# A change to a kernel

A Trainium2 kernel in raw Bass. Each change is traced through the code before it is run; then its result is given, and at the end why.

## The inputs

From the reference program:

~~~python
kernel_name = 'mk_flamingo_gated_d2_seqx_r8_1b9f37'
~~~

The reference program's inputs, by name, type and shape:

~~~text
x: float32 [16, 128, 256]
ctx_1024: float32 [16, 128, 128]
mask_BxS2_bf1: bool [16, 128]
g_xattn: float32 [2]
g_ffn: float32 [2]
L0_xattn_Wq: float32 [256, 2048]
L0_xattn_Wk: float32 [128, 2048]
L0_xattn_Wv: float32 [128, 2048]
L0_xattn_Wo: float32 [2048, 256]
L0_xattn_gq: float32 [128]
L0_xattn_gk: float32 [128]
L0_ffn_gate_W_packed: int32 [2048, 128]
L0_ffn_gate_scales: float32 [2048, 8]
L0_ffn_up_W_packed: int32 [2048, 128]
L0_ffn_up_scales: float32 [2048, 8]
L0_ffn_down_W_packed: int32 [256, 1024]
L0_ffn_down_scales: float32 [256, 64]
L1_xattn_Wq: float32 [256, 2048]
L1_xattn_Wk: float32 [128, 1024]
L1_xattn_Wv: float32 [128, 1024]
L1_xattn_Wo: float32 [2048, 256]
L1_ffn_W_router: float32 [8, 256]
L1_ffn_W_sgate: float32 [1, 256]
L1_ffn_Ws_gate_up: float32 [256, 1408]
L1_ffn_Ws_down: float32 [704, 256]
L1_ffn_We_gate_up: float32 [8, 256, 352]
L1_ffn_We_down: float32 [8, 176, 256]
~~~

## The kernel

This version passes the check below. Parts that the changes do not touch are left out, as marked.

~~~python
from contextlib import ExitStack
import concourse.bass as bass
from concourse import mybir
F32 = mybir.dt.float32
F32R = mybir.dt.float32r
I32 = mybir.dt.int32
U8 = mybir.dt.uint8
F8 = mybir.dt.float8e3
ALU = mybir.AluOpType
ACT = mybir.ActivationFunctionType
AX = mybir.AxisListType
P = 128
# ... lines 13 to 15 left out
H = 16
# ... lines 17 to 19 left out
QH = 4
NQ = H // QH
# ... lines 22 to 24 left out
I_SH, I_MOE, E = 704, 176, 8
# ... lines 26 to 59 left out
    def __init__(self, nc, core, name, tiles=None):
        self.nc, self.core = nc, core
# ... lines 62 to 100 left out
class EarlyWeights:
    def __init__(self, nc, core, offset, a):
        def at(name, shape, first):
            return nc.alloc_sbuf_tensor_at(name, shape, F32, offset=offset + 4 * first)
# ... lines 105 to 114 left out
def prepare_second(nc, core, Wq, w, a, early, norm):
    kv, rep = SKV, H // SKV
    nq_t, nk_t, nv_t = KD * H // 4, kv // 4, kv // 4
    with ExitStack() as ctx:
# ... lines 119 to 127 left out
        filled, hi_done, drained, split_done = (sem(n) for n in ("bank_filled", "hi_done", "transposes_drained", "split_done"))
# ... lines 129 to 139 left out
        with nc.Block() as block:
# ... lines 141 to 151 left out
            def _(pe):
                for n, (kind, i) in enumerate(units):
# ... lines 154 to 186 left out
                    last.then_inc(filled, 1)
# ... lines 188 to 194 left out
            def _(act):
                for n, (kind, i) in enumerate(units):
                    act.wait_ge(filled, n + 1)
# ... lines 198 to 219 left out
def quad_order(j):
    text = """
        K0 S1 Kc0 X0 EX0 Sm1 W0 R0 Kq0 K1 K2 W1 Rp0 K3 EX1 Kc1 Kq1 Kc2 Kr0 Kc3 X1 T0 R1 Th0 Kq2 S2 Kr1 Tl0 Kq3
        Q0 C0 Rp1 T1 Q1 Kr2 S3 Qv0 Kr3 Sm2 Ch0 KN0 QT0 Cl0 Th1 Qv1 KH0 Qq0 W2 EX2 Sm3 QTc0 Tl1 Q2 R2 Qr0 EX3 C1
        Rp2 Qq1 QT1 Qv2 Q3 Ch1 R3 Qr1 T2 QTc1 Cl1 Qv3 Qq2 Qr2 KT0 Th2 KH1 Tl2 CT0 KTc0 W3 KH2 KT1 Rp3 QT2 C2 Qq3
        KH3 LNA0 KTc1 E0 QTc2 Ch2 E1 T3 KT2 Th3 KTc2 KT3 KTc3 Qp0 Qp1 Qp2 Cl2 QT3 Tl3 QTc3 LNB0 C3 Qr3 Ch3
        CT1 Cl3 Qp3 CN0 S4 Sm4"""
    only = {"LNA": 2, "LNB": 2, "X": 3, "CT": 2, "CN": NQ - 1, "E": NQ}
    order = []
    for word in text.split():
        name, i = word.rstrip("01234"), int(word[-1])
        if only.get(name, j) == j:
            order.append((name, i % GB, j + i // GB))
    return order
def second_order():
    early = {(0, 0): "LA0", (0, 1): "LA1", (0, 2): "PL0", (0, 3): "E0 E1", (1, 0): "NA0", (1, 1): "NA1", (1, 2): "LB0", (1, 3): "LB1", (2, 0): "LB2",
             (2, 1): "LB3", (2, 2): "X0 X1", (3, 1): "CM0"}
    late = {(0, 0): "RQ1", (0, 1): "RK0 LA2 LA3", (0, 2): "PL1", (0, 3): "SC0", (1, 0): "LM0 SC1", (1, 1): "NA2 NA3 SC2", (1, 2): "NM0 SC3",
            (1, 3): "NB0 NB1", (2, 0): "NB2 NB3", (2, 1): "NX0 NX1", (2, 3): "RT0 RL0", (3, 1): "RS0", (3, 2): "RQ0", (3, 3): "CN0"}
    early_last = {(0, 2): "PL0", (0, 3): "E0 E1", (1, 0): "NA0", (1, 1): "NA3"}
    late_last = {(0, 0): "RQ1", (0, 1): "RK0", (0, 2): "PL1", (0, 3): "SC0", (1, 0): "NA1 NA2 SC1", (1, 1): "NM0 SC2", (1, 2): "NB0 NB1 SC3",
                 (1, 3): "NB2 NB3", (2, 0): "NX0 NX1", (2, 1): "RT0 RL0", (2, 2): "RS0", (2, 3): "RQ0"}
    final = """
        T0 Th0 Tl0 W0 EX1 S2 R1 Rp1 Sm2 C0 Ch0 Cl0 EA2 RQ1
        T1 Th1 Tl1 W1 EX2 S3 R2 Rp2 Sm3 SH0 C1 Ch1 Cl1 EA3 RK0
        T2 Th2 Tl2 PL0 W2 EX3 R3 Rp3 SH1 C2 Ch2 Cl2 SH2 XF0 WB0
        T3 Th3 Tl3 W3 SH3 WB1 C3 Ch3 Cl3 WB2 SH4 XF1 WB3 SH5 PL1 E0 E1"""
    order = []
    def heads(names, i, k):
        group, j = divmod(k + i // GB - 1, NQ)
        if k + i // GB < G * NQ:
            order.extend((group, name, i % GB, j + 1) for name in names.split())
    def project(i, k):
        group, j = divmod(k - 1, NQ)
        if k < G * NQ:
            order.extend((group, name, i, j) for name in ("Q", "Qc"))
    def beside(words, g, routed):
        for word in words.split():
            name, i = word[:-1], int(word[-1])
            if name in ROUTE:
                if routed >= 0:
                    order.append((routed + 1, name, i, NQ - 1))
            elif name in NEXT:
                if g + 1 < G:
                    order.append((g, name, i, NQ - 1))
            elif g:
                order.append((g - 1, name, i, NQ))
    beside("LB0 LB1 LB2 LB3 X0 X1", -1, -1)
    for i in range(GB):
        project(i, 0)
    heads("S Sm EA EX", 0, 0)
    heads("S Sm EA", 1, 0)
    beside("CM0 CN0", -1, -1)
    order.append((0, "SR", 0, NQ - 1))
    heads("R Rp", 0, 0)
    project(0, 1)
    project(1, 1)
    for k in range(G * NQ - 1):
        g, q = divmod(k, NQ)
        routed = g - 1 if q else g - 2
        for i in range(GB):
            ahead, behind = ((early_last, late_last) if g == G - 1 else (early, late))
            heads("T Th Tl", i, k)
            beside(ahead.get((q, i), ""), g, routed)
            if k:
                heads("W", i, k)
            heads("EX", i + 1, k)
            heads("S", i + 2, k)
            heads("R Rp", i + 1, k)
            heads("Sm", i + 2, k)
            heads("C Ch Cl", i, k)
            beside(" ".join(w for w in behind.get((q, i), "").split() if w[:-1] != "SC"), g, routed)
            beside(" ".join(w for w in behind.get((q, i), "").split() if w[:-1] == "SC"), g, g - 2)
            heads("EA", i + 2, k)
            project(*((i + 2, k + 1) if i < 2 else (i - 2, k + 2)))
    for word in final.split():
        name, i = word.rstrip("0123456789"), int(word[-1])
        if name in ROUTE:
            order.append((G - 1, name, i, NQ - 1))
        elif name in ("SH", "XF", "WB", "E"):
            order.append((G - 1, name, i, NQ))
        else:
            heads(name, i, G * NQ - 1)
    return order
# ... lines 304 to 312 stand in the diff
    pre = NQ - 1
# ... lines 314 to 327 stand in the diff
    return {"start": start, "first": first, "body": body, "last": last}
def with_weights(order, behind):
    out = []
    for name, i, j in order:
        out.append((name, i, j))
        for word in behind.get(f"{name}{i}", "").split():
            out.append((word[:-1], int(word[-1]), 0))
    return out
def attention(nc, core, block, layer, w, a, gate_up, norm, norm_after, packed, router):
    L = layer
    ctx_dram = a["ctx_1024"]
    with ExitStack() as ctx:
        def sb(name, shape, dt=F32):
            return ctx.enter_context(nc.sbuf_tensor(f"{name}_a{L}", shape, dt))
        def pair(name, shape):
            return [sb(f"{name}_{p}", shape, F32R) for p in ("hi", "lo")]
        sems = {}
        def sem(name):
            if name not in sems:
                sems[name] = core.sem(f"{name}_a{L}")
            return sems[name]
        q = sb("q", [P, 2, QH, N])
        probs = sb("probs", [P, 2, QH, P])
        pt = pair("pt", [P, QH * P])
        pc = pair("pc", [P, 2, GB, QH, P])
        xt = w["xt"] if L == 1 else pair("xt", [P, KD, N])
        cn = pair("cn", [P, GB, P])
        ctx_raw = sb("ctx_raw", [P, GB, P])
        xn = sb("xn", [P, GB, D])
        nmax = sb("nmax", [P, 2, QH])
        nbias = sb("nbias", [P, 2, QH])
        den = sb("den", [P, 2, QH])
        rden = sb("rden", [P, 2, QH])
        if L == 0:
            q_tok = sb("q_tok", [P, 2, QH * P])
            q_sq = sb("q_sq", [P, 2, QH * P])
            k_raw = sb("k_raw", [P, GB, QH * P])
            k_sq = sb("k_sq", [P, 2, QH * P])
            kt = sb("kt", [P, GB, QH * P])
            ct = pair("ct", [P, GB, P])
            small = sb("small", [P, 6])
            k_ss = sb("k_ss", [P, GB * QH])
            k_r = sb("k_r", [P, GB * QH])
            q_ss = sb("q_ss", [P, GB, QH])
            q_r = sb("q_r", [P, 2, GB, QH])
        else:
            cm = sb("cm", [P, GB, P])
            scores = probs
        out_bank = core.bank[0:2]
        proj_bank, s_bank, t_bank, c_bank = core.bank[2:4], core.bank[4:6], core.bank[6], core.bank[7]
        root = float(P) ** -0.5
        def out_of(b):
            return out_bank[b // 2][:, b % 2 * D:(b % 2 + 1) * D]
        def quads(g, j):
            return g * NQ + j
        def nth(per, m, i):
            return m * per + (i + 1)
        def round_of(name, g, j):
            if name in PROJ:
                return quads(g, j + 1)
            if name in NEXT:
                return g + 1
            if name in ROUTE:
                return max(g - 1, 0)
            if name == "E":
                return g
            if name in WEIGHTS:
                return 0
            return quads(g, j)
        per = {"X": 2, "CT": 2, "K": 4, "Q": 4, "KT": 4, "QT": 4, "NX": 2, "SR": 1, "RT": 1, "RK": 1, "XF": 2, "VT": 4, "VO": 8}
        filled = {n: sem(f"{n.lower()}_filled") for n in per if n not in ROUTE and n != "XF" and (L == 0 or n not in WEIGHTS)}
        released = {"X": sem("x_split"), "CT": sem("ct_split"), "K": sem("k_copied"), "KT": sem("kt_copied"),
                    "Q": sem("q_tok_copied" if L == 0 else "q_copied"), "QT": sem("q_copied")}
        if L == 0:
            released.update({"VT": sem("vt_copied"), "VO": sem("vo_split")})
            orders = orders_of()
            rings = {}
            for part, order in orders.items():
                ring = [s for s in order if s[0] in RING]
                shift = len(ring) % 2 if part == "start" else 0
                rings[part] = ring, {s: (n + shift) % 2 for n, s in enumerate(ring)}
            assert all(len(rings[part][0]) % 2 == 0 and rings[part][0][-2:] == rings["body"][0][-2:] for part in ("first", "body"))
# ... lines 410 to 414 left out
        def walk(emit):
            if L == 0:
                for s in orders["start"]:
                    emit("start", -1, *s)
                for s in orders["first"]:
                    emit("first", 0, *s)
# ... lines 421 to 428 left out
        def bank_of(part, g, name, i, j):
            fill = (DRAINED.get(name, name), i, j)
# ... lines 431 to 434 left out
        def _(sp):
# ... lines 436 to 439 left out
            if L == 0:
# ... lines 441 to 458 left out
                for t in range(2, NQ):
# ... lines 460 to 470 left out
            sp.wait_ge(filled["Q"], 4 * G * NQ)
# ... lines 472 to 476 left out
        def _(pe):
            def bank_free(part, g, step):
# ... lines 479 to 490 left out
                elif part == "first":
# ... lines 492 to 497 left out
            def step(part, g, name, i, j):
# ... lines 499 to 507 left out
                if name == "X":
# ... lines 509 to 512 left out
                elif name == "VT":
# ... lines 514 to 517 left out
                elif name == "VO":
# ... lines 519 to 523 left out
                elif name == "CT":
# ... lines 525 to 530 left out
                elif name == "K":
                    if i % 2 == 0:
                        pe.wait_ge(sem("ct_split"), nth(2, g + (j + 1) // NQ, i // 2))
                    t = (j + 1) % NQ
# ... lines 535 to 538 left out
                elif name == "Q":
                    if i == 0:
                        pe.wait_ge(sem("x_split"), nth(2, g + (j + 1) // NQ, 1))
                        if L == 0:
                            pe.wait_ge(sem("wq_split"), (j + 1) % NQ + 1)
                    h = (j + 1) % NQ * QH + i
                    cols = slice((j + 1) % NQ * QH * P, ((j + 1) % NQ + 1) * QH * P)
                    for k in range(KD if L == 0 else 0):
                        last = three_pass(nc, bank[:, :], [a[:, k, i * P:(i + 1) * P] for a in xt], [a[:, k, cols] for a in w["q"]],
                                          k == 0, k == KD - 1)
                    for k in range(KD if L == 1 else 0):
                        last = three_pass(nc, bank[:, :], [a[:, k, h * P:(h + 1) * P] for a in w["q"]], [a[:, k, :] for a in xt],
                                          k == 0, k == KD - 1)
                elif name == "KT":
                    pe.wait_ge(sem("kh_ready"), nth(4, m, i))
                    for h in range(QH):
                        last = nc.tensor.transpose(bank[:, h * P:(h + 1) * P], k_raw[:, i, h * P:(h + 1) * P], core.ident[:, :])
                elif name == "QT":
                    pe.wait_ge(sem("q_tok_copied"), nth(4, m, i))
                    for h in range(QH):
                        last = nc.tensor.transpose(bank[:, h * P:(h + 1) * P], q_tok[:, i % 2, h * P:(h + 1) * P], core.ident[:, :])
                elif name == "S":
                    if i == 0:
                        pe.wait_ge(sem("q_copied"), nth(4, quads(g, j), 3))
                        if L == 0:
                            pe.wait_ge(sem("kt_copied"), nth(4, quads(g, j), 3))
                    bank = s_bank[i % 2]
                    if L == 1:
                        batch = (g + j // NQ) * GB + i
                        keys = w["ctx_t"][:, bass.ds(batch * P, P)]
                    for h in range(QH):
                        last = nc.tensor.matmul(bank[:, h * P:(h + 1) * P], q[:, j % 2, h, i * P:(i + 1) * P],
                                                kt[:, i, h * P:(h + 1) * P] if L == 0 else keys, start=True, stop=True)
                    last.then_inc(sem("s_filled"), 1)
                    return
                elif name == "T":
                    pe.wait_ge(sem("probs_scaled"), nth(4, m, i))
                    for h in range(QH):
                        last = nc.tensor.transpose(t_bank[:, h * P:(h + 1) * P], probs[:, i % 2, h, :], core.ident[:, :])
                    last.then_inc(sem("t_filled"), 1)
                    return
                elif name == "C":
                    if i == 0 and j == NQ:
                        pe.wait_ge(sem("cn_ready"), g + 2)
                    pe.wait_ge(sem("pt_ready"), nth(4, m, i))
                    pe.wait_ge(sem("pc_ready"), m * 4 + i + credit("pc_ready"))
                    last = three_pass(nc, c_bank[:, :], [a[:, i, :] for a in cn], [a[:, :] for a in pt], True, True)
                    last.then_inc(sem("c_filled"), 1)
                    return
                elif name == "W":
                    if i == 0:
                        pe.wait_ge(sem("pc_ready"), nth(4, m - 1, GB - 1) + credit("pc_ready"))
                    if i == 0 and j == 1:
                        pe.wait_ge(sem("out_read"), 2 * g + credit("out_read"))
                    if L == 0 and i % 2 == 0:
                        pe.wait_ge(sem("vo_split"), (j - 1) * 2 + i // 2 + 1)
                    hh = (j - 1) * QH + i
                    for b in range(GB):
                        last = three_pass(nc, out_of(b), [a[:, (j - 1) % 2, b, i, :] for a in pc], [a[:, hh, :] for a in w["vo"]],
                                          hh == 0 and b % 2 == 0, hh == H - 1 and b % 2 == 1)
                    last.then_inc(sem("w_done"), 1)
                    return
                elif name == "WB":
                    pe.wait_ge(sem("pc_ready"), nth(4, m - 1, i) + credit("pc_ready"))
                    for h in range(QH):
                        last = three_pass(nc, out_of(i), [a[:, (j - 1) % 2, i, h, :] for a in pc], [a[:, H - QH + h, :] for a in w["vo"]],
                                          False, h == QH - 1 and i % 2 == 1)
                    last.then_inc(sem("w_done"), 1)
                    return
                else:
                    return
                last.then_inc(filled[name], 1)
            step.engine = pe
            walk(step)
        @block.scalar
        def _(act):
            def step(part, g, name, i, j):
                m = round_of(name, g, j)
                fill = DRAINED.get(name, name)
                bank = bank_of(part, g, name, i, j)
                if name in ROUTE:
                    router.scalar_step(act, name, m, i, bank)
                elif name == "XF":
                    gate_up.tokens_hi(act, 0, i, bank)
# ... lines 623 to 629 stand in the diff
                elif name == "CT":
                    nc.scalar.activation(flat(ct[0][:, 2 * i:2 * i + 2, :]), bank[:, 0:2 * P], ACT.Copy).then_inc(sem("ct_hi_ready"), 1)
                elif name == "WK":
                    act.wait_ge(sem(f"wk_loaded{i}"), 16)
                    cols = slice(i * QH * P, (i + 1) * QH * P)
                    nc.scalar.activation(w["k"][0][:, cols], w["k_raw"][:, cols], ACT.Copy).then_inc(sem("wk_hi"), 1)
                elif name == "WQ":
# ... lines 637 to 645 stand in the diff
                        nc.scalar.activation(core.gates[:, :], small[:, 0:4], ACT.Tanh).then_inc(sem("gates_made"), 1)
                elif name == "KTc":
                    if part == "start" and i == 0:
                        act.wait_ge(sem("gain_made"), 1)
                    nc.scalar.activation(kt[:, i, :], bank[:, :], ACT.Copy, scale=w["gain"][:, 0:1]).then_inc(sem("kt_copied"), 1)
                elif name == "Qq":
                    act.wait_ge(sem("q_tok_copied"), nth(4, m, i))
                    nc.scalar.activation(q_sq[:, i % 2, :], q_tok[:, i % 2, :], ACT.Square).then_inc(sem("q_squared"), 1)
                elif name == "QTc":
                    nc.scalar.activation(q[:, (j + 1) % 2, :, i * P:(i + 1) * P], bank[:, :].rearrange("p (h t) -> p h t", t=P),
                                         ACT.Copy).then_inc(sem("q_copied"), 1)
                elif name == "Qc":
                    nc.scalar.activation(q[:, (j + 1) % 2, i, :], bank[:, :], ACT.Copy).then_inc(sem("q_copied"), 1)
                elif name == "Kq":
                    act.wait_ge(sem("k_summed"), nth(4, m, i) - 2 + credit("k_summed"))
                    act.wait_ge(sem("k_copied"), nth(4, m, i))
                    nc.scalar.activation(k_sq[:, i % 2, :], k_raw[:, i, :], ACT.Square).then_inc(sem("k_squared"), 1)
                elif name in ("EX", "EA"):
                    act.wait_ge(sem("bias_ready"), nth(4, m, i))
                    for h in range(QH) if L == 0 else range(1) if name == "EA" else range(1, QH):
                        scale = q_r[:, j % 2, i, h:h + 1] if L == 0 else root
                        last = nc.scalar.activation(probs[:, i % 2, h, :], s_bank[i % 2][:, h * P:(h + 1) * P] if L == 0 else scores[:, i % 2, h, :], ACT.Exp,
                                                    bias=nbias[:, i % 2, h:h + 1], scale=scale, accum_out=den[:, i % 2, h:h + 1])
                    if name == "EX":
                        last.then_inc(sem("exp_done"), 1)
                elif name == "Th":
                    act.wait_ge(sem("t_filled"), nth(4, m, i))
                    nc.scalar.activation(pt[0][:, :], t_bank[:, :], ACT.Copy).then_inc(sem("pt_hi_ready"), 1)
                elif name == "Ch":
                    act.wait_ge(sem("c_filled"), nth(4, m, i))
                    nc.scalar.activation(flat(pc[0][:, j % 2, i, :, :]), c_bank[:, :], ACT.Copy).then_inc(sem("pc_hi_ready"), 1)
                elif name == "CN":
                    if L == 0:
                        act.wait_ge(sem("ctx_loaded"), m * 16 + 16)
                        src = ctx_raw
                    else:
                        act.wait_ge(sem("ctx_masked"), m + 1)
                        src = cm
                    nc.scalar.activation(flat(cn[0][:, :, :]), flat(src[:, :, :]), ACT.Copy).then_inc(sem("cn_hi_ready"), 1)
            step.engine = act
            walk(step)
        @block.vector
        def _(dve):
            def step(part, g, name, i, j):
                m = round_of(name, g, j)
                fill = DRAINED.get(name, name)
                bank = bank_of(part, g, name, i, j)
                if name in ROUTE:
                    router.vector_step(dve, name, m, i, bank)
                elif name == "XF":
                    gate_up.tokens_lo(dve, 0, i, bank)
                elif name == "SH":
                    gate_up.weights_lo(dve, i)
                elif name == "LNF":
                    norm_after.statistics(dve, 0)
                elif name == "LNA":
                    if L == 0:
                        dve.wait_ge(core.x_loaded[part != "start"], 16 if part == "start" else 16 * (G - 1))
                    norm.statistics(dve, m)
                elif name == "LNB":
                    norm.normalise(dve, m, xn, sem("xn_ready"))
                elif name == "LA":
                    norm.batch_statistics(m, i)
                elif name == "LM":
                    norm.moments(dve, m)
                elif name == "LB":
                    norm.normalise_batch(dve, m, i, xn, sem("xn_ready"))
                elif name == "X":
                    dve.wait_ge(sem("x_hi_ready"), nth(2, m, i))
                    nc.vector.tensor_tensor(xt[1][:, i, :], bank[:, :], f32(xt[0][:, i, :]), ALU.subtract).then_inc(sem("x_split"), 1)
                elif name == "CT":
                    dve.wait_ge(sem("ct_hi_ready"), nth(2, m, i))
                    hi, lo = (flat(c[:, 2 * i:2 * i + 2, :]) for c in ct)
                    nc.vector.tensor_tensor(lo, bank[:, 0:2 * P], f32(hi), ALU.subtract).then_inc(sem("ct_split"), 1)
                elif name == "WK":
                    dve.wait_ge(sem("wk_hi"), i + 1)
                    cols = slice(i * QH * P, (i + 1) * QH * P)
                    nc.vector.tensor_tensor(w["k"][1][:, cols], w["k_raw"][:, cols], f32(w["k"][0][:, cols]), ALU.subtract).then_inc(sem("wk_split"), 1)
                elif name == "WQ":
# ... lines 725 to 735 stand in the diff
                    dve.wait_ge(filled["K"], nth(4, m, i))
                    nc.vector.tensor_copy(k_raw[:, i, :], bank[:, :]).then_inc(sem("k_copied"), 1)
                elif name == "Kr":
                    dve.wait_ge(sem("k_squared"), nth(4, m, i))
                    nc.vector.tensor_reduce(k_ss[:, i * QH:(i + 1) * QH], k_sq[:, i % 2, :].rearrange("p (h d) -> p h d", d=P), AX.X,
                                            ALU.add).then_inc(sem("k_summed"), 1)
                elif name == "KN":
                    if part == "start":
                        dve.wait_ge(sem("gains_loaded"), 32)
                        nc.vector.scalar_tensor_tensor(out=w["gain"][:, :], in0=small[:, 4:5], scalar=float(P) ** 0.5, in1=small[:, 5:6],
                                                       op0=ALU.mult, op1=ALU.mult).then_inc(sem("gain_made"), 1)
                    dve.wait_ge(sem("k_summed"), nth(4, m, GB - 1) + credit("k_summed"))
                    nc.vector.tensor_scalar(k_ss[:, :], k_ss[:, :], P * EPS, None, ALU.add).then_inc(sem("k_ss_ready"), 1)
                elif name == "Qr":
                    dve.wait_ge(sem("q_squared"), nth(4, m, i))
                    nc.vector.tensor_reduce(q_ss[:, i, :], q_sq[:, i % 2, :].rearrange("p (h d) -> p h d", d=P), AX.X,
                                            ALU.add).then_inc(sem("q_summed"), 1)
                    dve.wait_ge(sem("q_summed"), nth(4, m, i))
                    nc.vector.tensor_scalar(q_ss[:, i, :], q_ss[:, i, :], P * EPS, None, ALU.add).then_inc(sem("q_ss_ready"), 1)
                elif name == "Sm":
                    dve.wait_ge(sem("s_filled"), nth(4, m, i))
                    if L == 0:
                        nc.vector.tensor_reduce(nmax[:, i % 2, :], s_bank[i % 2][:, :].rearrange("p (h s) -> p h s", s=P), AX.X, ALU.max,
                                                negate=True).then_inc(sem("max_ready"), 1)
                    else:
                        batch = (g + j // NQ) * GB + i
                        if m or i > 1:
                            dve.wait_ge(sem("exp_done"), nth(4, m, i) - 2)
                        for h in range(QH):
                            last = nc.vector.tensor_tensor_reduce(scores[:, i % 2, h, :], s_bank[i % 2][:, h * P:(h + 1) * P], w["bias"][:, batch * P:(batch + 1) * P],
                                                                  1.0, -3.0e38, ALU.add, ALU.max, nmax[:, i % 2, h:h + 1])
                        last.then_inc(sem("max_ready"), 1)
                    if L == 0 and i == 0:
                        dve.wait_ge(sem("q_norm_ready"), nth(4, m, QH - 1))
                    dve.wait_ge(sem("max_ready"), nth(4, m, i))
                    if L == 0:
                        last = nc.vector.tensor_tensor(nbias[:, i % 2, :], nmax[:, i % 2, :], q_r[:, j % 2, i, :], ALU.mult)
                    else:
                        last = nc.vector.tensor_scalar(nbias[:, i % 2, :], nmax[:, i % 2, :], -root, None, ALU.mult)
                    last.then_inc(sem("bias_ready"), 1)
                elif name == "R":
                    dve.wait_ge(sem("exp_done"), nth(4, m, i))
                    nc.vector.reciprocal(rden[:, i % 2, :], den[:, i % 2, :]).then_inc(sem("rden_ready"), 1)
                elif name == "Tl":
                    dve.wait_ge(sem("pt_hi_ready"), nth(4, m, i))
                    nc.vector.tensor_tensor(pt[1][:, :], t_bank[:, :], f32(pt[0][:, :]), ALU.subtract).then_inc(sem("pt_ready"), 1)
                elif name == "Cl":
                    dve.wait_ge(sem("pc_hi_ready"), nth(4, m, i))
                    hi, lo = (flat(c[:, j % 2, i, :, :]) for c in pc)
                    nc.vector.tensor_tensor(lo, c_bank[:, :], f32(hi), ALU.subtract).then_inc(sem("pc_ready"), 1)
                elif name == "CM":
                    dve.wait_ge(sem("ctx_loaded"), m * 16 + 16)
                    mask = w["mask_col"][:, bass.ds(m * GB, GB)].unsqueeze(2).to_broadcast([P, GB, P])
                    nc.vector.tensor_tensor(cm[:, :, :], ctx_raw[:, :, :], mask, ALU.mult).then_inc(sem("ctx_masked"), 1)
                elif name == "CN":
                    dve.wait_ge(sem("cn_hi_ready"), m + 1)
                    src = ctx_raw if L == 0 else cm
                    nc.vector.tensor_tensor(flat(cn[1][:, :, :]), flat(src[:, :, :]), f32(flat(cn[0][:, :, :])),
                                            ALU.subtract).then_inc(sem("cn_ready"), 1)
                elif name == "E":
                    dve.wait_ge(sem("w_done"), g * H + (H if L == 0 or g < G - 1 else H - QH + 2 * i + 2))
                    if L == 0:
                        dve.wait_ge(sem("gates_made"), 1)
                    here = flat(core.x[:, bass.ds(g * GB + 2 * i, 2), :])
                    nc.vector.scalar_tensor_tensor(out=here, in0=out_bank[i][:, :], scalar=core.gates[:, L:L + 1], in1=here,
                                                   op0=ALU.mult, op1=ALU.add).then_inc(sem("out_read"), 1)
            for first in ["pc_ready", "out_read"] + (["k_summed"] if L == 0 else []):
                dve.sem_inc(sem(first), credit(first))
            step.engine = dve
            walk(step)
        @block.gpsimd
        def _(pool):
            def step(part, g, name, i, j):
                m = round_of(name, g, j)
                if name in ROUTE:
                    router.gpsimd_step(pool, name, m, i, None)
                elif name == "LNF":
                    norm_after.root(pool, 0)
                elif name in ("LNA", "LM"):
                    norm.root(pool, m)
# ... lines 816 to 841 left out
        return {"weights_used": (sem("w_done"), G * H - QH + GB), "scores_read": (sem("max_ready"), 4 * G * NQ), "probs_read": (sem("pt_ready"), 4 * G * NQ),
                "context_read": (sem("pc_ready"), 4 * G * NQ + credit("pc_ready")), "sums_read": (sem("out_read"), 2 * G + credit("out_read"))}
def flamingo(nc, a, out):
    with ExitStack() as whole:
        core = Core(nc, whole)
# ... lines 847 to 893 left out
class PackedWeights:
    BLOCK = 32
    CODE_BITS = 0xB8 - 256 << 24
    W = 3 * P
# ... lines 898 to 921 left out
class SharedFront:
    def __init__(self, nc, core, router):
        self.nc, self.core, self.router = nc, core, router
# ... lines 925 to 936 left out
        self.filled, self.x_hi_ready, self.released = core.sem("x_filled_f1"), core.sem("x_hi_ready_f1"), core.sem("x_released_f1")
# ... lines 938 to 950 left out
    def transpose_tokens(self, m, k, bank):
        for b in range(GB):
            last = self.nc.tensor.transpose(bank[:, b * P:(b + 1) * P], self.router.pay[:, m * GB + b, k * P:(k + 1) * P], self.core.ident[:, :])
        last.then_inc(self.filled, 1)
    def tokens_hi(self, act, m, k, bank):
        act.wait_ge(self.filled, 2 * m + k + 1)
# ... lines 957 to 970 left out
def feed_forward(nc, core, early, norm, packed):
    NT = NF0 // P
    LAG = 2
    with ExitStack() as ctx:
# ... lines 975 to 991 left out
        codes = nc.alloc_sbuf_tensor_at("codes_dq", [P, 2, 2, packed.W], I32, offset=xt_space + late)
        value = nc.alloc_sbuf_tensor_at("value_dq", [P, 2, 2 * packed.W], F32, offset=xt_space + 4 * G * KD * N + late)
# ... lines 994 to 1000 left out
        ahead = {3: ["LNA 0"], 5: ["LNB 0"], 7: ["X 0", "X 1"]}
        late = {10: ["LNA 0"], 12: ["LNB 0"], 14: ["X 0", "X 1"]}
# ... lines 1003 to 1019 left out
        start = steps("SC 0", "CO 0", "VA 0", "LNB 0", "CO 1", "VA 1", "X 0", "X 1", "DG 0", "DD 0", "CO 2", "DG 1", "DD 1", "VA 2", "CO 3") + group_order(False, True)
        orders = {"start": start, "body": group_order(True, True), "last": group_order(True, False)}
        per = {"X": 2, "DG": NT, "DD": NT}
        filled = {n: sem(f"{n.lower()}_filled") for n in per}
        released = {n: sem(f"{n.lower()}_released") for n in filled}
        rings = {}
        for part, order in orders.items():
# ... lines 1027 to 1043 left out
        with nc.Block() as block:
# ... lines 1045 to 1049 left out
            def _(pe):
# ... lines 1051 to 1058 left out
                def step(part, g, name, i, groups):
# ... lines 1060 to 1062 left out
                    if name == "X":
# ... lines 1064 to 1067 left out
                    elif name == "GU":
                        if i == 0:
                            pe.wait_ge(released["X"], 2 * m + 2)
# ... lines 1071 to 1099 left out
                    last.then_inc(filled[name], 1)
# ... lines 1101 to 1103 left out
            def _(act):
# ... lines 1105 to 1107 left out
                def step(part, g, name, i, groups):
                    m = g + groups
                    bank = misc[rings[part][1][(name, i, groups)]] if name in per else None
                    if name == "X":
                        act.wait_ge(filled[name], nth(2, m, i))
                        nc.scalar.activation(xt_of(0, i, m), bank[:, :], ACT.Copy).then_inc(sem("x_hi_ready"), 1)
                    elif name == "DG":
                        act.wait_ge(filled["DG"], i + 1)
                        nc.scalar.activation(gu[0][:, :, :, i * P:(i + 1) * P], bank[:, :].rearrange("p (s k n) -> p s k n", s=2, k=KD),
                                             ACT.Copy).then_inc(sem("dg_hi_ready"), 1)
                    elif name == "DD":
                        act.wait_ge(filled["DD"], i + 1)
# ... lines 1120 to 1130 left out
            def _(dve):
# ... lines 1132 to 1135 left out
                def step(part, g, name, i, groups):
# ... lines 1137 to 1142 left out
                    elif name == "X":
                        dve.wait_ge(sem("x_hi_ready"), nth(2, m, i))
                        nc.vector.tensor_tensor(xt_of(1, i, m), bank[:, :], f32(xt_of(0, i, m)),
                                                ALU.subtract).then_inc(released["X"], 1)
# ... lines 1147 to 1189 left out
            def _(pool):
                def step(part, g, name, i, groups):
# ... lines 1192 to 1194 left out
                    elif name == "VA":
                        if i == 0:
                            pool.wait_ge(sem("scaled"), 1)
                        if i >= 2:
                            pool.wait_ge(filled["DD"], i - 1)
# ... lines 1200 to 1217 left out
class Router:
    def __init__(self, nc, core, a, offset):
        self.nc, self.core, self.a, self.end = nc, core, a, offset
# ... lines 1221 to 1231 left out
        self.before, self.ones = at("before", [P, P], F32R), at("ones", [P, P], F32R)
# ... lines 1233 to 1252 left out
        self.filled = {n: sem(f"{n.lower()}_filled") for n in ("SR", "NX", "RT", "RK")}
        self.released = {n: sem(f"{n.lower()}_released") for n in ("SR", "NX", "RT", "RK")}
# ... lines 1255 to 1261 left out
    def tensor_step(self, pe, name, m, i, bank):
# ... lines 1263 to 1272 left out
        elif name == "RT":
# ... lines 1274 to 1280 left out
        elif name == "RK":
# ... lines 1282 to 1292 left out
        last.then_inc(self.filled[name], 1)
    def scalar_step(self, act, name, m, i, bank):
        nc = self.nc
        if name == "SR":
            act.wait_ge(self.filled["SR"], 1)
            nc.scalar.activation(flat(self.weights[:, :, :]), bank[:, 0:KD * NF], ACT.Copy).then_inc(self.released["SR"], 1)
        elif name == "NX":
            act.wait_ge(self.filled["NX"], 2 * m + i + 1)
            if m and i == 0:
                act.wait_ge(self.filled["RT"], m)
            nc.scalar.activation(self.tokens[:, i, :], bank[:, :], ACT.Copy).then_inc(self.released["NX"], 1)
        elif name == "RL":
# ... lines 1305 to 1310 left out
    def vector_step(self, dve, name, m, i, bank):
# ... lines 1312 to 1321 left out
        elif name == "RL":
            dve.wait_ge(self.filled["RT"], m + 1)
            nc.vector.tensor_copy(logit[:, :, :], bank[:, 0:64].rearrange("p (b r) -> p b r", r=16)[:, :, 0:NF]).then_inc(self.released["RT"], 1)
            dve.wait_ge(self.released["RT"], m + 1)
            self.chained(dve, nc.vector.tensor_reduce(self.lmax[:, :], logit[:, :, 1:NF], AX.X, ALU.max))
# ... lines 1327 to 1329 left out
        elif name == "RS":
            dve.wait_ge(self.exp_ready, m + 1)
            nc.vector.tensor_reduce(sums[:, :, 0:1], expd[:, :, 1:NF], AX.X, ALU.add)
# ... lines 1333 to 1336 left out
        elif name == "RQ":
# ... lines 1338 to 1346 left out
            else:
                self.chained(dve, nc.vector.tensor_tensor(above[:, :, :, :], above[:, :, :, :], ties[:, :, :, :], ALU.add))
                self.chained(dve, nc.vector.tensor_reduce(rank[:, :, :], above[:, :, :, :], AX.X, ALU.add))
                if m:
                    dve.wait_ge(self.filled["RK"], m)
# ... lines 1352 to 1354 left out
        elif name == "PL" and i == 0:
            if m == 0:
                dve.wait_ge(self.counted, 6)
            dve.wait_ge(self.filled["RK"], m + 1)
            placed = bank[:, 0:GB * E].rearrange("p (b e) -> p b e", e=E)
            nc.vector.tensor_tensor(facts[:, 0, :, :], placed, self.base[:, m:m + 1, :].to_broadcast([P, GB, E]), ALU.add)
            nc.vector.tensor_tensor(self.base[:, m + 1, :], self.base[:, m, :], bank[:, 64:64 + E], ALU.add).then_inc(self.released["RK"], 1)
        elif name == "PL":
            dve.wait_ge(self.released["RK"], m + 1)
# ... lines 1364 to 1366 left out
            self.chained(dve, nc.vector.tensor_reduce(picked[:, :, :, :].rearrange("p r q b -> p (r q b)"),
                                                      prod[:, :, :, :].rearrange("p r q n -> p (r q n)").rearrange("p (x e) -> p x e", e=E), AX.X, ALU.add))
# ... lines 1369 to 1373 left out
    def gpsimd_step(self, pool, name, m, i, bank):
        nc, before, tri, base = self.nc, self.before, self.tri, self.base
        if name == "SR":
# ... lines 1377 to 1379 left out
            for tile, pattern, first, lanes in ((self.pay[:, :, D:D + 1], [[2 * P, B]], 0, 2), (self.facts[:, 2, :, :], [[0, GB], [1, E]], 0, 0),
                                                (base[:, 0, :], [[REGION, E]], 0, 0), (self.lane[:, :], [[0, 1]], 0, 1),
                                                (self.spill[:, :], [[P, 40]], 2 * B * P, 1), (self.number[:, :], [[1, 40]], 0, 0)):
                nc.gpsimd.iota(tile, pattern, base=first, channel_multiplier=lanes, allow_small_or_imprecise_dtypes=True).then_inc(self.counted, 1)
# ... lines 1384 to 1396 left out
def routed_feed_forward(nc, core, block, a, out_dram, gate_up, router, home, attended):
# ... lines 1398 to 1426 left out
    expert_f, first, local, expert_i, row_i = [at(n, router.scratch + 160 * k, [P, 40], t) for k, (n, t) in enumerate(
        (("expert_f", F32), ("first", F32), ("local", F32), ("expert_i", I32), ("row_i", I32)))]
# ... lines 1429 to 1447 left out
    extras = {
        0: ["NB 3 0", "NB 3 1", "NB 3 2", "NB 3 3", "SC 2 0", "SC 2 1", "SC 2 2", "SC 2 3"],
        1: ["X 1 0", "X 1 1", "SD 0", "SD 1", "SD 2"],
        2: ["NX 3 0", "NX 3 1", "SD 3", "SD 4", "SD 5"],
        3: ["RT 3", "SE 0", "SE 1", "RL 3"],
        4: ["RS 3", "RQ 3 0"],
        5: ["RQ 3 1"],
        6: ["RK 3", "SE 2", "SE 3"],
        7: ["PL 3 0", "PL 3 1", "SC 3 0", "SC 3 1", "SC 3 2", "SC 3 3", "SE 4"],
        8: ["TB 0"],
        9: ["X 2 0", "X 2 1", "SE 5"],
# ... lines 1459 to 1489 left out
    for j in range(TILES + 1):
# ... lines 1491 to 1495 left out
        order += steps(f"X {LAST} {j - 8}") if j in (8, 9) else []
# ... lines 1497 to 1500 left out
    filled = {"X": gate_up.filled, "XT": sem("xt_filled"), **router.filled}
    released = {"X": gate_up.released, "XT": sem("xt_released"), **router.released}
    ring = [s for s in order if s[0] in filled]
    def count(step):
        name, arg = step[0], step[1:]
        if name in ("X", "NX"):
# ... lines 1507 to 1510 left out
    def routing_bank(step):
        fill = {"RL": ("RT", *step[1:]), "PL": ("RK", step[1])}.get(step[0], step)
# ... lines 1513 to 1516 left out
    def _(sp):
# ... lines 1518 to 1531 left out
        for j in range(TILES):
# ... lines 1533 to 1537 left out
            if j >= 3:
                sp.wait_ge(filled["XT"], j - 2)
# ... lines 1540 to 1543 left out
        sp.wait_ge(filled["X"], 2 * G)
# ... lines 1545 to 1548 left out
        def store(first, batches):
            sp.dma_start(out_dram[first:first + batches].rearrange("b s d -> s b d"), core.x[:, first:first + batches, :]).then_inc(sem("stored"), 16)
# ... lines 1551 to 1558 left out
    def _(pe):
        def ring_bank(step):
# ... lines 1561 to 1564 left out
            else:
                pe.wait_ge(router.released["RK"], G - 1)
# ... lines 1567 to 1569 left out
        for step in order:
# ... lines 1571 to 1574 left out
            elif name == "X":
                gate_up.transpose_tokens(*arg, bank)
            elif name == "GU":
                s, = arg
                m, i = divmod(s, SLOTS)
                if i == 0:
                    pe.wait_ge(released["X"], 2 * m + 2)
# ... lines 1582 to 1617 left out
            elif name == "XT":
# ... lines 1619 to 1622 left out
                last.then_inc(filled["XT"], 1)
# ... lines 1624 to 1663 left out
    def _(act):
# ... lines 1665 to 1668 left out
        for step in order:
# ... lines 1670 to 1673 left out
            elif name == "X":
# ... lines 1675 to 1700 left out
            elif name == "XT":
                j, = arg
                act.wait_ge(filled["XT"], j + 1)
# ... lines 1704 to 1725 left out
    def _(dve):
# ... lines 1727 to 1733 left out
        def table():
# ... lines 1735 to 1744 left out
            chained(nc.vector.tensor_reduce(st, mine, AX.X, ALU.add))
# ... lines 1746 to 1748 left out
            chained(nc.vector.tensor_reduce(expert_f[:, :], over, AX.X, ALU.add))
            chained(nc.vector.tensor_tensor(over, over, nt.unsqueeze(1).to_broadcast([P, 40, E]), ALU.mult))
            chained(nc.vector.tensor_reduce(first[:, :], over, AX.X, ALU.add))
            chained(nc.vector.tensor_tensor(local[:, :], number[:, :], first[:, :], ALU.subtract))
# ... lines 1753 to 1755 left out
            chained(nc.vector.scalar_tensor_tensor(out=first[:, :], in0=expert_f[:, :], scalar=float(REGION), in1=goal[:, :], op0=ALU.mult, op1=ALU.add))
            nc.vector.tensor_copy(expert_i[:, :], expert_f[:, :])
            nc.vector.scalar_tensor_tensor(out=row_i[:, :], in0=local[:, :], scalar=float(P), in1=first[:, :], op0=ALU.mult,
                                           op1=ALU.add).then_inc(sem("table_ready"), 1)
        for step in order:
# ... lines 1761 to 1766 left out
            elif name == "X":
# ... lines 1768 to 1850 left out
    def _(pool):
        for step in order:
# ... lines 1853 to 1855 left out
            elif name == "TB":
                pool.wait_ge(router.filled["RT"], G)
# ... lines 1858 to 1890 left out
~~~

## The check

Each version is built for the chip and then run in the instruction-level simulator with its race detector on. The run must end, and the outputs must be finite and agree with the reference within bounds. A version can fail by a data race, a semaphore race, a deadlock, NaN or inf, wrong values, a read of memory that it has not written, or a refusal by the build. The simulator fills memory that was never written with NaN and refuses most reads of bytes that still belong to an earlier tile.

## Change 1, to the kernel above

~~~diff
--- before.py
+++ after.py
@@ -304,9 +304,9 @@
 ROUTE = ("SR", "NA", "NM", "NB", "NX", "RT", "RL", "RS", "RQ", "RK", "PL", "SC")
 NEXT = ("LNA", "LNB", "LA", "LM", "LB", "X", "CT", "CM", "CN")
 PROJ = ("K", "Kc", "Kq", "Kr", "KN", "KH", "KT", "KTc", "Q", "Qc", "Qv", "Qq", "Qr", "Qp", "QT", "QTc")
-WEIGHTS = ("WK", "WQ", "VT", "VO")
+WEIGHTS = ("WK", "WQ", "VT", "VTc", "VO", "VOc")
 RING = ("X", "CT", "K", "Q", "KT", "QT", "SR", "NX", "RT", "RK", "XF", "VT", "VO")
-DRAINED = {"Kc": "K", "Qc": "Q", "Qv": "Q", "KTc": "KT", "QTc": "QT", "RL": "RT", "PL": "RK"}
+DRAINED = {"Kc": "K", "Qc": "Q", "Qv": "Q", "KTc": "KT", "QTc": "QT", "RL": "RT", "PL": "RK", "VTc": "VT", "VOc": "VO"}
 def orders_of():
     def each(j, *names):
         return [(name, i, j) for i in range(4) for name in names]
@@ -314,14 +314,14 @@
     def listed(text):
         return [(word.rstrip("0123"), int(word[-1]), pre) for word in text.split()]
     start = listed("""
-        WK0 CT0 CT1 LNA0 K0 Kc0 K1 Kc1 Kq0 LNB0 Kr0 K2 Kc2 Kq1 Kr1 K3 Kc3 Kq2 Kr2 Kq3 Kr3 WQ0 X0 X1 KN0 KH0 KH1 KH2 KH3 VT0 VT1
-        Q0 Qv0 Q1 Qq0 QT0 QTc0 Qr0 Qp0 Qv1 VT2 Q2 Qq1 QT1 QTc1 Qr1 Qp1 Qv2 VT3 Q3 Qq2 QT2 QTc2 Qr2 Qp2 Qv3 WK1 Qq3 QT3 QTc3 Qr3 Qp3
+        WK0 CT0 CT1 LNA0 K0 Kc0 K1 Kc1 Kq0 LNB0 Kr0 K2 Kc2 Kq1 Kr1 K3 Kc3 Kq2 Kr2 WQ0 X0 X1 Kq3 Kr3 KN0 KH0 KH1 KH2 KH3 VT0 VTc0 VT1 VTc1
+        Q0 Qv0 Qq0 Q1 Qv1 Qq1 Qr0 Qp0 Q2 QT0 QTc0 Qv2 Qq2 Qr1 Qp1 Q3 QT1 QTc1 Qv3 Qq3 Qr2 Qp2 QT2 QTc2 WK1 Qr3 Qp3 QT3 QTc3
         KT0 KTc0 KT1 KTc1 KT2 KTc2 KT3 KTc3""")
-    start += [("S", 0, NQ), ("Sm", 0, NQ), ("CN", 0, pre)] + listed("WQ1")
-    start += with_weights([s for s in quad_order(NQ) if s[0] not in ("W", "E")], {"Kc3": "VO0", "KTc3": "VO1", "Rp2": "WK2", "Rp3": "WQ2"})
+    start += [("S", 0, NQ), ("Sm", 0, NQ), ("CN", 0, pre)] + listed("WQ1 VT2 VTc2 VT3 VTc3")
+    start += with_weights([s for s in quad_order(NQ) if s[0] not in ("W", "E")], {"Kc3": "VO0", "Tl0": "VOc0", "KTc3": "VO1", "QTc3": "VOc1", "Rp2": "WK2", "Rp3": "WQ2"})
     body = [s for j in range(1, NQ + 1) for s in quad_order(j)]
-    first = with_weights(quad_order(1), {"Kc3": "VO2", "KTc3": "VO3", "Rp2": "WK3", "Rp3": "WQ3"})
-    first += with_weights(quad_order(2), {"Kc3": "VO4", "KTc3": "VO5"}) + with_weights(quad_order(3), {"Kc3": "VO6", "KTc3": "VO7"}) + quad_order(NQ)
+    first = with_weights(quad_order(1), {"Kc3": "VO2", "Tl0": "VOc2", "KTc3": "VO3", "QTc3": "VOc3", "Rp2": "WK3", "Rp3": "WQ3"})
+    first += with_weights(quad_order(2), {"Kc3": "VO4", "Tl0": "VOc4", "KTc3": "VO5", "QTc3": "VOc5"}) + with_weights(quad_order(3), {"Kc3": "VO6", "Tl0": "VOc6", "KTc3": "VO7", "QTc3": "VOc7"}) + quad_order(NQ)
     last = [s for j in range(1, NQ) for s in quad_order(j)
             if s[0] not in NEXT and not (j == NQ - 1 and s[0] in PROJ) and s[2] < NQ]
     last += [("LNF", 0, NQ)] + each(NQ, "W") + [("E", 0, NQ), ("E", 1, NQ)]
@@ -623,7 +623,7 @@
                 elif name == "SH":
                     act.wait_ge(sem("s_filled"), 4 * G * NQ)
                     gate_up.weights_hi(act, i)
-                if name in ("X", "CT", "KTc", "Qc", "QTc", "VT", "VO"):
+                if name in ("X", "CT", "KTc", "Qc", "QTc", "VTc", "VOc"):
                     act.wait_ge(filled[fill], nth(per[fill], m, i))
                 if name == "X":
                     nc.scalar.activation(xt[0][:, i, :], bank[:, :], ACT.Copy).then_inc(sem("x_hi_ready"), 1)
@@ -637,9 +637,9 @@
                     act.wait_ge(sem(f"wq_loaded{i}"), 16)
                     cols = slice(i * QH * P, (i + 1) * QH * P)
                     nc.scalar.activation(w["q"][0][:, :, cols], w["q_raw"][:, :, cols], ACT.Copy).then_inc(sem("wq_hi"), 1)
-                elif name == "VT":
+                elif name == "VTc":
                     nc.scalar.activation(flat(w["v_t"][:, 4 * i:4 * i + 4, :]), bank[:, :], ACT.Copy).then_inc(sem("vt_copied"), 1)
-                elif name == "VO":
+                elif name == "VOc":
                     nc.scalar.activation(flat(w["vo"][0][:, 2 * i:2 * i + 2, :]), bank[:, :], ACT.Copy).then_inc(sem("vo_hi"), 1)
                     if i == 7:
                         act.wait_ge(sem("small_loaded"), 32)
@@ -725,11 +725,13 @@
                     dve.wait_ge(sem("wq_hi"), i + 1)
                     cols = slice(i * QH * P, (i + 1) * QH * P)
                     nc.vector.tensor_tensor(w["q"][1][:, :, cols], w["q_raw"][:, :, cols], f32(w["q"][0][:, :, cols]), ALU.subtract).then_inc(sem("wq_split"), 1)
-                elif name == "VO":
+                elif name == "VOc":
                     dve.wait_ge(sem("vo_hi"), i + 1)
                     hi, lo = (flat(v[:, 2 * i:2 * i + 2, :]) for v in w["vo"])
                     nc.vector.tensor_tensor(lo, bank[:, :], f32(hi), ALU.subtract).then_inc(sem("vo_split"), 1)
                 elif name == "Qv":
+                    if part == "start" and i >= 2:
+                        dve.wait_ge(filled["QT"], i - 1)
                     dve.wait_ge(filled["Q"], nth(4, m, i))
                     nc.vector.tensor_copy(q_tok[:, i % 2, :], bank[:, :]).then_inc(sem("q_tok_copied"), 1)
                 elif name == "Kc":
~~~

### Trace

1. The hunks in order.
 - Tables: `WEIGHTS` gains `VTc` and `VOc`, and `DRAINED` maps them to `VT` and `VO`. `RING` is unchanged.
 - `start`: `WQ0 X0 X1` move ahead of `Kq3 Kr3`. The Q/QT/Qv/Qq/Qr sequence is reordered. `VT2 VT3` move behind `S0 Sm0 CN0 WQ1`.
 - `start` quad and `first`: each `VO` fill keeps its place, and a `VOc` drain is added after `Tl0` or `QTc3`.
 - ScalarE: the fill wait and the copies keyed `VT`/`VO` become `VTc`/`VOc` (`vt_copied`, `vo_hi`).
 - VectorE: `VO` becomes `VOc` (`vo_split`), and `Qv` in `start` with i >= 2 waits on `filled["QT"]`.

2. Names. `VTc0` through `listed` becomes ("VTc",0,pre), and `VT0` becomes ("VT",0,pre). `with_weights` gives `VO0` and `VOc0` both j = 0. `bank_of` builds `(DRAINED.get(name, name), i, j)`, so the key matches the fill, and each pair sits in the same part. `round_of` returns 0 for both through `WEIGHTS`, so the wait is `nth(4,0,i)` or `nth(8,0,i)`: `VOc7` waits for 8, the eighth `VO`. Bare `VT`/`VO` now match no branch on ScalarE or VectorE. On TensorE the drains presumably end in the `else: return`, as `Kc` does.

3. Ring parity. `start` holds the same number of ring steps, because VT2/VT3 only move, so `shift` is unchanged. The added drains are not in `RING`. The last two ring steps of `first` come from `quad_order(NQ)`, which is untouched, so the assertion still holds.

4. Ahead of its quad part, the start ring is now CT0 CT1 K0 K1 K2 K3 X0 X1 VT0 VT1 Q0 Q1 Q2 QT0 Q3 QT1 QT2 QT3 KT0-KT3 VT2 VT3, on two banks. The body of `bank_free` is left out; its use with `released` implies a wait on the release of the fill two places earlier. Under that: Q0 needs VTc0, Q1 needs VTc1, Q2 needs Qv0, QT0 needs Qv1, Q3 needs Qv2, QT1 needs QTc0, QT2 needs Qv3, QT3 needs QTc1, KT0 needs QTc2, KT1 needs QTc3, VT2 needs KTc2, VT3 needs KTc3. Each named drain stands earlier in the list than the fill that needs it.

5. Can Qv2 overwrite `q_tok[:,0]` while QT0 reads it? Q2 is now filled before QT0, so `filled["Q"]` = 3 no longer covers QT0. The new wait is `filled["QT"]` >= i - 1 = 1 for Qv2 and 2 for Qv3. QT increments once per transpose set, on its last transpose, and matmuls complete in program order on TensorE, so 1 means QT0 has read slot 0 and 2 means QT1 has read slot 1. That hazard is closed exactly.

6. The other reader of `q_tok` is Qq on ScalarE. VectorE order is Qv0 Qv1 Qr0 Qv2 Qr1 Qv3 Qr2 Qr3. Qr0 waits `q_squared` >= 1, so Qq0 is finished before Qv2. Qr1 waits for 2, so Qq1 is finished before Qv3.

7. `q_sq` has two slots. Qq2 rewrites slot 0, which Qr0 reads. Qq2 waits `q_tok_copied` >= 3, that is Qv2, which follows Qr0's `dve.wait_ge(sem("q_summed"), 1)` on the same queue. That wait is on the reduction's own completion, so the read is finished. Qq3 waits for 4 (Qv3), after Qr1's `q_summed` 2. In the following quad Qq0 waits for 5, and its Qv0 lies behind Qr2. Qq1 waits for 6, behind Qr3.

8. Does the new VectorE wait make a cycle? QT0 needs `q_tok_copied` 1 and Qv1, both issued before Qv2. QT1 needs `q_tok_copied` 2, QTc0, and Q3 ahead of it on TensorE, which needs Qv2. Qv3 comes after all of these. ScalarE runs Qq0 Qq1 QTc0 Qq2 QTc1 Qq3 QTc2, and each input appears earlier in the list. Since every engine walks one list and all these waits point backward, no cycle appears. In the quad part of `start`, `part` is still "start", but QT already stands at 4 or more, so the added wait passes; there Q2 comes after QT0 and Q3 after QT1, so `filled["Q"]` orders the reuse.

9. The K move. Kq3 waits `k_summed` at 2 + credit (Kr1) and `k_copied` 4, then writes `k_sq[:,1]`, which Kr1 has read. Kr3 after X1 waits `k_squared` 4. X0 and X1 on VectorE need only ScalarE's X halves, which precede Kq3. WQ0 needs its load and `wq_hi`; Q0 needs `wq_split` 1. KN still waits for four sums.

10. `VO`/`VOc` placement, quad 1: K3 Kc3 VO2 T0 Th0 S2 Tl0 VOc2 Kq3 Q0 Q1. Q0 replaces K3 and Q1 replaces VO2; VOc2 needs only VO2. In quad 3, X1 stands between VO6 and Q0, so Q0 needs VOc6. VOc6 follows Tl0, which needs T0, and T0 precedes Q0 on TensorE. This is no cycle.

11. Second drain: KT3 KTc3 VO3 QT3 Tl3 QTc3 VOc3. QT3 replaces KT3, already drained. The next ring fill (K0, or CT1 in quad 2) replaces VO and comes after VOc. `three_pass` on C3 needs Tl3, which precedes VOc on VectorE.

12. Consumers. W at j = 1 needs `vo_split` 1 and 2, produced in `start`. At j = 4 it needs 7 and 8, produced by VOc6 and VOc7 in quad 3. `gates_made` comes with VOc7, before E in quad 4. VT2 and VT3 are drained before VO0, so any `vt_copied` wait on TensorE can be met. The first S still waits `q_copied` 4 and `kt_copied` 4, both earlier.

13. The sync queue's load waits are left out. A load that waits on all four VT while WQ1 depends on it would be new trouble, but no printed line shows one.

14. The riskiest access is Qv2's rewrite of `q_tok` with Q2 filled ahead of QT0; `dve.wait_ge(filled["QT"], i - 1)` closes it, and Qr's waits close the Qq side. The ring order is acyclic and the counts agree. The forecast is a pass, with the unseen load waits as the remaining risk.

Verdict before the run: it passes the check (chance of passing: 84 in 100).

### Result

The version passed the check.

## Why change 1 passed

A near version failed with a data race:

~~~text
RaceCondition: Single-core race (core 0)
WRITE(q_tok_a0) without proper synchronization with prior op READ(q_tok_a0) which is PE instruction #51, but this WRITE is only synchronized with PE instructions through #50.
Prior Instruction I-176 :  PE Matmult wait:S[q_tok_copied_a0]>=1 out=[dt.float32@bank3_set:[[512, 128], [1, 128]]] in=[dt.float32@ident_set:[[128, 128], [1, 128]], dt.float32@q_tok_a0_set:[[1024, 128], [1, 128]]] start_tensor_calc=True stop_tensor_calc=True is_transpose=True tile_size=(128, 128) tile_position=(0, 0) 
[cut]
~~~

From that version to this one:

~~~diff
--- before.py
+++ after.py
@@ -731,4 +731,6 @@
                     nc.vector.tensor_tensor(lo, bank[:, :], f32(hi), ALU.subtract).then_inc(sem("vo_split"), 1)
                 elif name == "Qv":
+                    if part == "start" and i >= 2:
+                        dve.wait_ge(filled["QT"], i - 1)
                     dve.wait_ge(filled["Q"], nth(4, m, i))
                     nc.vector.tensor_copy(q_tok[:, i % 2, :], bank[:, :]).then_inc(sem("q_tok_copied"), 1)
~~~

The easiest place to break is the two-slot `q_tok`. `Qv2` writes `q_tok[:, i % 2, :]`, slot 0, which `QT0` transposes. The old `start` listed `QT0` before `Q2`. VectorE's wait on `filled["Q"]` at 3 therefore came from work behind `QT0` in TensorE's order, and that order protected the slot. The new list has `Q2 QT0`, so 3 no longer covers the transposes.

The line `dve.wait_ge(filled["QT"], i - 1)` restores the order: 1 for `Qv2` and 2 for `Qv3`, each raised by the last transpose of `QT0` or `QT1`. The Trainium skill's TensorE page says matmuls complete in program order, so that increment covers the whole set.

The near version lacks just this wait. Its message names a WRITE of `q_tok_a0` against PE instruction #51, a transpose with `wait:S[q_tok_copied_a0]>=1`, which is `QT0`. The write was synchronized only through #50, likely `Q2`'s last matmul. The writing instruction is cut off and is likely `Qv2`.

The deciding rule comes from code and message: a wait on an earlier TensorE instruction does not cover a later read.

On a chip. No chip run of this version is shown, and a pass in the simulator leaves that open.

The trace in hindsight. The forecast was right. Step 5 decided it: it named the near version's race and the wait that closes it. Recounted: the ring order and two-back releases of step 4, VectorE's order `Qv0 Qv1 Qr0 Qv2 Qr1 Qv3 Qr2 Qr3`, the `Kq3` wait of 2 + credit, and the `vo_split` values 1, 2, 7 and 8. Step 4 rested on the left-out body of `bank_free`, step 2 on a presumption about undisplayed TensorE lines, and step 13 on left-out load waits. The pass settles those doubts for the simulator.

To carry over. When a reorder moves a matmul ahead of the transposes that read a double-buffered tile, check whether the rewriter's only wait was on that matmul; if so, it needs a wait that covers the transposes, such as one on their own increment or on that of work behind them in TensorE's order.
